# A change to a kernel

A Trainium2 kernel in Tile for eight cores. Each change is traced through the code before it is run; then its result is given, and at the end why.

## The inputs

From the reference program:

~~~python
kernel_name = 'mk_seq_preln_d1_jaxref_r8_a8c573'
_drawn_inputs = setup_float32
def setup_float32(seed: int=0):
    np.random.seed(seed)
    _w = jnp.asarray
    def _L0_attn_setup():
        import jax, jax.numpy as jnp
        import numpy as np
        B, T, E, H = (2, 256, 128, 16)
        D = E // H
        key = jax.random.key(0)
        k = jax.random.split(key, 6)
        return {'x': jax.random.normal(k[0], (B, T, E), dtype=jnp.float32), 'w_att_val': jax.random.normal(k[1], (H, D, D), dtype=jnp.float32) * (6.0 / D) ** 0.5, 'wv_w': jax.random.normal(k[2], (E, E), dtype=jnp.float32) * E ** (-0.5), 'wv_b': jnp.zeros((E,), dtype=jnp.float32), 'out_w': jax.random.normal(k[3], (E, E), dtype=jnp.float32) * E ** (-0.5), 'out_b': jnp.zeros((E,), dtype=jnp.float32)}
    _L0_attn_in = _L0_attn_setup()
    def _L0_ffn_setup():
        import jax, jax.numpy as jnp
        import numpy as np
        B, T, C, E, K, CAP, H = (8, 256, 128, 8, 2, 512, 512)
        key = jax.random.key(0)
        ks = jax.random.split(key, 6)
        s = 0.02
        return {'x': jax.random.normal(ks[0], (B, T, C), jnp.float32), 'rw1': s * jax.random.normal(ks[1], (C, H), jnp.float32), 'rb1': jnp.zeros((H,), jnp.float32), 'rw2': s * jax.random.normal(ks[2], (H, E), jnp.float32), 'rb2': jnp.zeros((E,), jnp.float32), 'ew1': s * jax.random.normal(ks[3], (E, C, H), jnp.float32), 'eb1': jnp.zeros((E, H), jnp.float32), 'ew2': s * jax.random.normal(ks[4], (E, H, C), jnp.float32), 'eb2': jnp.zeros((E, C), jnp.float32)}
    _L0_ffn_in = _L0_ffn_setup()
    _d = {'L0_attn_x': _L0_attn_in['x'], 'L0_attn_w_att_val': _L0_attn_in['w_att_val'], 'L0_attn_wv_w': _L0_attn_in['wv_w'], 'L0_attn_wv_b': _L0_attn_in['wv_b'], 'L0_attn_out_w': _L0_attn_in['out_w'], 'L0_attn_out_b': _L0_attn_in['out_b'], 'L0_ffn_rw1': _L0_ffn_in['rw1'], 'L0_ffn_rb1': _L0_ffn_in['rb1'], 'L0_ffn_rw2': _L0_ffn_in['rw2'], 'L0_ffn_rb2': _L0_ffn_in['rb2'], 'L0_ffn_ew1': _L0_ffn_in['ew1'], 'L0_ffn_eb1': _L0_ffn_in['eb1'], 'L0_ffn_ew2': _L0_ffn_in['ew2'], 'L0_ffn_eb2': _L0_ffn_in['eb2']}
    _x0 = _d['L0_attn_x']
    _d['L0_attn_x'] = jax.random.normal(jax.random.fold_in(jax.random.key(0), 1), (8, 512, 128), dtype=_x0.dtype)
    del _x0
    return _d
def setup_float32(seed=0):
    import zlib
    import numpy as np
    out = dict(_drawn_inputs(seed))
    spreads = {'L0_attn_wv_b': (0.0, 0.1),
     'L0_attn_out_b': (0.0, 0.1),
     'L0_ffn_rb1': (0.0, 0.1),
     'L0_ffn_rb2': (0.0, 0.1),
     'L0_ffn_eb1': (0.0, 0.757),
     'L0_ffn_eb2': (0.0, 0.1)}
    factors = {'L0_ffn_ew1': 2.693}
    for name, (base, spread) in spreads.items():
        noise = np.random.default_rng([zlib.crc32(name.encode()), seed]).standard_normal(out[name].shape)
        drawn = base * np.exp(spread * noise) if base else spread * noise
        out[name] = jnp.asarray(drawn.astype(out[name].dtype))
    for name, factor in factors.items():
        out[name] = (out[name] * factor).astype(out[name].dtype)
    return out
def setup_inputs():
    return {k: jnp.asarray(v).astype(jnp.bfloat16) for k, v in setup_float32(0).items()}
~~~

## The kernel

This version passes the check below.

~~~python
import numpy as np
import ml_dtypes
import concourse.bass as bass
import concourse.tile as tile
from concourse import mybir
from concourse.replica_groups import get_dma_mask_from_physical
from concourse.libnrt import CoreAddress, logical_to_physical_core_id
BF = mybir.dt.bfloat16
F32 = mybir.dt.float32
AF = mybir.ActivationFunctionType
OP = mybir.AluOpType
PSUM = bass.MemoryType.PSUM
def input_shard_spec():
    return {"L0_attn_x": (("core_a", "core_b", "hbm"), None, None)}
def kernel(tc, ins, outs):
    nc = tc.nc
    out = outs[0]
    x_d = ins["L0_attn_x"]
    NCH, NH, D, E, NE, HID = 4, 16, 8, 128, 8, 512
    cmat = np.zeros((128, 256), np.float32)
    cmat[:, 0:128] = np.eye(128)
    cmat[:, 128:256] = np.triu(np.ones((128, 128)), 1)
    cmat_d = nc.inline_tensor(cmat.astype(ml_dtypes.bfloat16), name="cmat")
    rk = np.zeros((8, 8, 128), np.float32)
    for p in range(8):
        rk[p, :p, :] = 1.0
    rk_d = nc.inline_tensor(rk, name="rankmask")
    with (
        tc.tile_pool(name="const", bufs=1) as cp,
        tc.tile_pool(name="pp", bufs=3) as pp,
        tc.tile_pool(name="wk", bufs=2) as wk,
        tc.tile_pool(name="sc", bufs=2, space=PSUM) as scp,
        tc.tile_pool(name="zp", bufs=2, space=PSUM) as zp,
        tc.tile_pool(name="mp", bufs=1, space=PSUM) as mp,
        tc.tile_pool(name="op", bufs=1, space=PSUM) as op_,
    ):
        xt = cp.tile([128, NCH, E], BF, name="xt")
        nc.sync.dma_start(out=xt[:], in_=x_d.rearrange("b (p c) e -> p (b c) e", c=NCH))
        cm = cp.tile([128, 256], BF, name="cm")
        nc.sync.dma_start(out=cm[:], in_=cmat_d[:])
        ident, tri = cm[:, 0:128], cm[:, 128:256]
        wbd = cp.tile([128, 4, 128], BF, name="wbd")
        nc.gpsimd.memset(wbd[:], 0.0)
        watt = ins["L0_attn_w_att_val"].rearrange("(g j) d e -> j d g e", j=4)
        for j in range(4):
            nc.sync.dma_start(out=wbd[32 * j:32 * j + 8, :, 32 * j:32 * j + 8], in_=watt[j])
        wvn = cp.tile([128, 128], BF, name="wvn")
        nc.sync.dma_start(out=wvn[:], in_=ins["L0_attn_wv_w"][:, :])
        won = cp.tile([128, 128], BF, name="won")
        nc.sync.dma_start(out=won[:], in_=ins["L0_attn_out_w"][:, :])
        wvb = cp.tile([128, 1], BF, name="wvb")
        nc.sync.dma_start(out=wvb[:], in_=ins["L0_attn_wv_b"].rearrange("(p o) -> p o", o=1))
        rows = cp.tile([1, 128 + 8], BF, name="rows")
        nc.sync.dma_start(out=rows[:, 0:128], in_=ins["L0_attn_out_b"].rearrange("(o e) -> o e", o=1))
        nc.sync.dma_start(out=rows[:, 128:136], in_=ins["L0_ffn_rb2"].rearrange("(o e) -> o e", o=1))
        outb, rb2 = rows[:, 0:128], rows[:, 128:136]
        wraw = cp.tile([128, 9, HID], BF, name="wraw")
        wlast = cp.tile([128, 9, HID], BF, name="wlast")
        w1 = cp.tile([128, 9, HID], BF, name="w1")
        w2 = cp.tile([128, NE, 4, E], BF, name="w2")
        rw2 = cp.tile([128, 4, NE], BF, name="rw2")
        b2b = cp.tile([128, NE, E], BF, name="b2b")
        rw1_d, ew1_d = ins["L0_ffn_rw1"], ins["L0_ffn_ew1"]
        nc.gpsimd.dma_start(out=wraw[:, 0, :], in_=rw1_d[:, :])
        nc.gpsimd.dma_start(out=wlast[:, 0, :], in_=rw1_d[127:128, :].broadcast_to([128, HID]))
        nc.gpsimd.dma_start(out=wraw[:, 1:9, :], in_=ew1_d.rearrange("e c h -> c e h"))
        nc.gpsimd.dma_start(
            out=wlast[:, 1:9, :],
            in_=ew1_d[:, 127:128, :].rearrange("e c h -> c e h").broadcast_to([128, NE, HID]),
        )
        nc.gpsimd.dma_start(out=rw2[:], in_=ins["L0_ffn_rw2"].rearrange("(j p) e -> p j e", p=128))
        nc.gpsimd.dma_start(out=w2[:], in_=ins["L0_ffn_ew2"].rearrange("e (j p) c -> p e j c", p=128))
        nc.gpsimd.dma_start(
            out=b2b[:],
            in_=ins["L0_ffn_eb2"].rearrange("(o e) c -> o e c", o=1).broadcast_to([128, NE, E]),
        )
        pid = nc.sync.partition_id()
        rmask = cp.tile([8, 128], F32, name="rmask")
        nc.sync.dma_start(out=rmask[:], in_=rk_d[bass.ds(pid, 1)].rearrange("o r m -> (o r) m"))
        cnt_sb = cp.tile([1, 8], F32, name="cnt_sb")
        cnt_all = cp.tile([8, 8], F32, name="cnt_all")
        mine = cp.tile([128, NCH, E], BF, name="mine")
        fin = cp.tile([128, 8, NCH * E], BF, name="fin")
        nc.vector.memset(fin[:].bitcast(mybir.dt.uint32), 0)
        ones_row = cp.tile([1, 128], BF, name="ones_row")
        nc.vector.memset(ones_row[:], 1.0)
        ones_col = cp.tile([128, 1], BF, name="ones_col")
        nc.vector.memset(ones_col[:], 1.0)
        eps = cp.tile([128, 1], F32, name="eps")
        nc.vector.memset(eps[:], 1e-5)
        groups = [list(range(8))]
        with tc.collective(replica_groups=groups, sems=2, shared_outs=[cnt_all[:], fin[:]]) as cc:
            s_cnt, s_fin = cc.sems
            xpad = cp.tile([128, NCH, NH, 32], BF, name="xpad")
            nc.gpsimd.memset(xpad[:].bitcast(mybir.dt.uint32), 0)
            nc.gpsimd.memset(xpad[:, :, :, 8:9], 1.0)
            st = wk.tile([128, NCH, 6], F32, name="st")
            mv = wk.tile([128, NCH, 2], F32, name="mv")
            for c in range(NCH):
                nc.vector.bn_stats(out=st[:, c, :], in_=xt[:, c, :])
            for c in range(NCH):
                nc.vector.bn_aggr(out=mv[:, c, :], in_=st[:, c, :])
            lnv = wk.tile([128, NCH], F32, name="lnv")
            rstd = wk.tile([128, NCH], F32, name="rstd")
            nc.scalar.preload_act_table_set("natural_log_exp_and_others")
            nc.scalar.activation(lnv[:], mv[:, :, 1], AF.Ln, bias=eps[:])
            nc.scalar.activation(rstd[:], lnv[:], AF.Exp, scale=-0.5)
            for c in range(NCH):
                nc.vector.tensor_scalar(
                    out=xpad[:, c, :, 0:8],
                    in0=xt[:, c, :].rearrange("p (h d) -> p h d", d=8),
                    scalar1=mv[:, c, 0:1], scalar2=rstd[:, c:c + 1],
                    op0=OP.subtract, op1=OP.mult,
                )
            xg = cp.tile([128, 4, 512], BF, name="xg")
            xw = cp.tile([128, 4, 512], BF, name="xw")
            scale = 1.0 / float(np.sqrt(8.0))
            def make_group(g):
                t = zp.tile([128, 512], BF, name="z")
                for c in range(NCH):
                    nc.tensor.transpose(t[:, 128 * c:128 * c + 128], xpad[:, c, 4 * g:4 * g + 4, :], ident)
                nc.vector.tensor_copy(out=xg[:, g, :], in_=t[:])
                t2 = zp.tile([128, 512], F32, name="z")
                nc.tensor.matmul(t2[:], lhsT=wbd[:, g, :], rhs=xg[:, g, :], start=True, stop=True)
                if g == 0:
                    nc.scalar.activation(xw[:, g, :], t2[:], AF.Copy, scale=scale)
                else:
                    nc.vector.tensor_scalar(out=xw[:, g, :], in0=t2[:], scalar1=scale, scalar2=None, op0=OP.mult)
            wvT = cp.tile([128, 128], BF, name="wvT")
            woT = cp.tile([128, 128], BF, name="woT")
            xT = cp.tile([128, 512], BF, name="xT")
            vaug = cp.tile([128, NCH, NH, 9], BF, name="vaug")
            xres = cp.tile([128, NCH, E], F32, name="xres")
            nc.gpsimd.memset(vaug[:, :, :, 8:9], 1.0)
            make_group(0)
            t = zp.tile([128, 256], BF, name="z")
            nc.tensor.transpose(t[:, 0:128], wvn[:], ident)
            nc.tensor.transpose(t[:, 128:256], won[:], ident)
            nc.vector.tensor_copy(out=wvT[:], in_=t[:, 0:128])
            nc.vector.tensor_copy(out=woT[:], in_=t[:, 128:256])
            t = zp.tile([128, 512], BF, name="z")
            xn = cp.tile([128, NCH, 128], BF, name="xn")
            nc.gpsimd.tensor_copy(out=xn[:].rearrange("p c (h d) -> p (c h) d", d=8), in_=xpad[:, :, :, 0:8].rearrange("p c h d -> p (c h) d"))
            for c in range(NCH):
                nc.tensor.transpose(t[:, 128 * c:128 * c + 128], xn[:, c, :], ident)
            nc.vector.tensor_copy(out=xT[:], in_=t[:])
            t = zp.tile([128, NCH, NH, 8], F32, name="z")
            for c in range(NCH):
                nc.tensor.matmul(t[:, c, :, :], lhsT=xT[:, 128 * c:128 * c + 128], rhs=wvT[:], start=True, stop=True)
            nc.vector.tensor_copy(out=vaug[:, :, :, 0:8], in_=t[:])
            for g in range(1, 4):
                make_group(g)
            t = zp.tile([128, 128], F32, name="z")
            nc.tensor.matmul(t[:], lhsT=wvb[:].broadcast_to([128, 128]), rhs=woT[:], start=True, stop=False)
            nc.tensor.matmul(t[:], lhsT=ones_row[:], rhs=outb, start=False, stop=True)
            cb = cp.tile([128, 128], F32, name="cb")
            nc.vector.tensor_copy(out=cb[:], in_=t[:])
            for c in range(NCH):
                nc.gpsimd.tensor_tensor(out=xres[:, c, :], in0=xt[:, c, :], in1=cb[:], op=OP.add)
            for i in range(9):
                nc.gpsimd.tensor_tensor(out=w1[:, i, :], in0=wraw[:, i, :], in1=wlast[:, i, :], op=OP.subtract)
            nc.gpsimd.dma_start(out=w1[127:128, 0, :], in_=ins["L0_ffn_rb1"].rearrange("(o h) -> o h", o=1))
            nc.gpsimd.dma_start(out=w1[127:128, 1:9, :], in_=ins["L0_ffn_eb1"].rearrange("(o e) h -> o e h", o=1))
            x1 = cp.tile([128, NCH, E], F32, name="x1")
            x2T = cp.tile([128, NCH, 128], BF, name="x2T")
            yall = cp.tile([128, NCH, NE, E], BF, name="yall")
            mask = cp.tile([128, NCH, NE], BF, name="mask")
            gate = cp.tile([128, NCH, NE], F32, name="gate")
            x2 = [cp.tile([128, 128], BF, name=f"x2_{i}") for i in range(2)]
            for i in range(2):
                nc.gpsimd.memset(x2[i][:, 127:128], 1.0)
            ops_ = {}
            def scores(c, u):
                g, q = divmod(u, 2)
                ps = scp.tile([128, 2, 4, 128], F32, name="s")
                for s in range(4):
                    for jj in range(2):
                        r0 = 32 * (2 * q + jj)
                        nc.tensor.matmul(
                            ps[:, jj, s, :],
                            lhsT=xg[r0:r0 + 9, g, 128 * s:128 * s + 128],
                            rhs=xw[r0:r0 + 9, g, 128 * c:128 * c + 128],
                            start=True, stop=True,
                        )
                pt = pp.tile([128, 2, 4, 128], BF, name="p")
                nc.scalar.activation(pt[:], ps[:], AF.Exp)
                return pt
            def pv(c, u, pt):
                if u == 0:
                    ops_[c] = op_.tile([128, NH, 9], F32, name="o")
                for jj in range(2):
                    h = 2 * u + jj
                    for s in range(4):
                        nc.tensor.matmul(
                            ops_[c][:, h, :], lhsT=pt[:, jj, s, :], rhs=vaug[:, s, h, :],
                            start=(s == 0), stop=(s == 3),
                        )
            def post(c):
                o = ops_[c]
                rz = wk.tile([128, NH, 1], F32, name="rz")
                nc.vector.reciprocal(out=rz[:], in_=o[:, :, 8:9])
                on = wk.tile([128, NH, 8], BF, name="on")
                nc.vector.tensor_tensor(out=on[:], in0=o[:, :, 0:8], in1=rz[:].broadcast_to([128, NH, 8]), op=OP.mult)
                t = zp.tile([128, 128], BF, name="z")
                nc.tensor.transpose(t[:], on[:].rearrange("p h d -> p (h d)"), ident)
                oT = wk.tile([128, 128], BF, name="oT")
                nc.vector.tensor_copy(out=oT[:], in_=t[:])
                t = zp.tile([128, 128], F32, name="z")
                nc.tensor.matmul(t[:], lhsT=oT[:], rhs=woT[:], start=True, stop=True)
                nc.vector.tensor_tensor(out=x1[:, c, :], in0=t[:], in1=xres[:, c, :], op=OP.add)
                st2 = wk.tile([128, 6], F32, name="st2")
                mv2 = wk.tile([128, 2], F32, name="mv2")
                nc.vector.bn_stats(out=st2[:], in_=x1[:, c, :])
                nc.vector.bn_aggr(out=mv2[:], in_=st2[:])
                l2 = wk.tile([128, 1], F32, name="l2")
                r2 = wk.tile([128, 1], F32, name="r2")
                nc.scalar.activation(l2[:], mv2[:, 1:2], AF.Ln, bias=eps[:])
                nc.scalar.activation(r2[:], l2[:], AF.Exp, scale=-0.5)
                xx = x2[c % 2]
                nc.vector.tensor_scalar(
                    out=xx[:, 0:127], in0=x1[:, c, 0:127], scalar1=mv2[:, 0:1], scalar2=r2[:],
                    op0=OP.subtract, op1=OP.mult,
                )
                t = zp.tile([128, 128], BF, name="z")
                nc.tensor.transpose(t[:], xx[:], ident)
                nc.vector.tensor_copy(out=x2T[:, c, :], in_=t[:])
                z = zp.tile([128, 4, 128], F32, name="z")
                for j in range(4):
                    nc.tensor.matmul(z[:, j, :], lhsT=w1[:, 0, 128 * j:128 * j + 128], rhs=x2T[:, c, :], start=True, stop=True)
                hr = wk.tile([128, 4, 128], BF, name="hr")
                nc.vector.tensor_scalar(out=hr[:], in0=z[:], scalar1=0.0, scalar2=None, op0=OP.max)
                lg = zp.tile([128, 8], F32, name="z")
                for j in range(4):
                    nc.tensor.matmul(lg[:], lhsT=hr[:, j, :], rhs=rw2[:, j, :], start=(j == 0), stop=False)
                nc.tensor.matmul(lg[:], lhsT=ones_row[:], rhs=rb2, start=False, stop=True)
                ls = wk.tile([128, 8], F32, name="ls")
                nc.vector.tensor_copy(out=ls[:], in_=lg[:])
                mx = wk.tile([128, 8], F32, name="mx")
                nc.vector.max(out=mx[:], in_=ls[:])
                nc.vector.tensor_scalar(out=mask[:, c, :], in0=ls[:], scalar1=mx[:, 1:2], scalar2=None, op0=OP.is_ge)
                ng = wk.tile([128, 1], F32, name="ng")
                nc.vector.tensor_scalar(out=ng[:], in0=mx[:, 0:1], scalar1=-1.0, scalar2=None, op0=OP.mult)
                ex = wk.tile([128, 8], F32, name="ex")
                nc.scalar.activation(ex[:], ls[:], AF.Exp, bias=ng[:])
                eg = wk.tile([128, 8], F32, name="eg")
                sm = wk.tile([128, 1], F32, name="sm")
                nc.vector.scalar_tensor_tensor(
                    out=eg[:], in0=ls[:], scalar=mx[:, 1:2], in1=ex[:], op0=OP.is_ge, op1=OP.mult, accum_out=sm[:],
                )
                rs = wk.tile([128, 1], F32, name="rs")
                nc.vector.reciprocal(out=rs[:], in_=sm[:])
                nc.vector.tensor_scalar(out=gate[:, c, :], in0=eg[:], scalar1=rs[:], scalar2=None, op0=OP.mult)
            ys = {}
            def ffn(c, e, tail):
                z = zp.tile([128, 4, 128], F32, name="z")
                for j in range(4):
                    nc.tensor.matmul(z[:, j, :], lhsT=w1[:, 1 + e, 128 * j:128 * j + 128], rhs=x2T[:, c, :], start=True, stop=True)
                hh = pp.tile([128, 4, 128], BF, name="h")
                if tail and e % 2 == 0:
                    nc.scalar.activation(hh[:], z[:], AF.Relu)
                else:
                    nc.vector.tensor_scalar(out=hh[:], in0=z[:], scalar1=0.0, scalar2=None, op0=OP.max)
                if e % 4 == 0:
                    ys[c] = mp.tile([128, 4, E], F32, name="m")
                for j in range(4):
                    nc.tensor.matmul(ys[c][:, e % 4, :], lhsT=hh[:, j, :], rhs=w2[:, e, j, :], start=(j == 0), stop=(j == 3))
                if e % 4 == 3:
                    nc.vector.tensor_tensor(out=yall[:, c, e - 3:e + 1, :], in0=ys[c][:], in1=b2b[:, e - 3:e + 1, :], op=OP.add)
            prev = None
            for c in range(NCH):
                for u in range(8):
                    pt = scores(c, u)
                    if prev is not None:
                        pv(*prev)
                        if prev[1] == 7:
                            post(prev[0])
                    prev = (c, u, pt)
                    k = 8 * c + u - 11
                    if 0 <= k:
                        ffn(k // 8, k % 8, False)
            pv(*prev)
            post(3)
            cps = zp.tile([1, 8], F32, name="z")
            for c in range(NCH):
                nc.tensor.matmul(cps[:], lhsT=ones_col[:], rhs=mask[:, c, :], start=(c == 0), stop=(c == 3))
            nc.vector.tensor_copy(out=cnt_sb[:], in_=cps[:])
            inc = cc.remote_dma_broadcast_einops(cnt_all[:], cnt_sb[:], remote_sem=s_cnt, repeat="R p c -> S (R p) c")
            cc.wait_inc(s_cnt, inc, acquire=[cnt_all[:]])
            for k in range(21, 32):
                ffn(k // 8, k % 8, True)
            po = op_.tile([128, NCH, NE], F32, name="o")
            for cq in range(NCH):
                nc.tensor.matmul(
                    po[:], lhsT=tri, rhs=mask[:, cq:cq + 1, :].broadcast_to([128, NCH, NE]), start=(cq == 0), stop=False,
                )
            for cq in range(NCH):
                for c in range(cq + 1, NCH):
                    nc.tensor.matmul(po[:, c, :], lhsT=ident, rhs=mask[:, cq, :], start=False, stop=False)
            for c in range(NCH):
                nc.tensor.matmul(po[:, c, :], lhsT=rmask[:], rhs=cnt_all[:], start=False, stop=(c == 3))
            gk = wk.tile([128, NCH, NE], F32, name="gk")
            nc.vector.scalar_tensor_tensor(out=gk[:], in0=po[:], scalar=512.0, in1=gate[:], op0=OP.is_lt, op1=OP.mult)
            for c in range(NCH):
                acc = wk.tile([128, E], F32, name="acc")
                nc.vector.scalar_tensor_tensor(
                    out=acc[:], in0=yall[:, c, 0, :], scalar=gk[:, c, 0:1], in1=x1[:, c, :], op0=OP.mult, op1=OP.add)
                for e in range(1, NE):
                    last = e == NE - 1
                    nxt = mine[:, c, :] if last else wk.tile([128, E], F32, name="acc")[:]
                    nc.vector.scalar_tensor_tensor(
                        out=nxt, in0=yall[:, c, e, :], scalar=gk[:, c, e:e + 1], in1=acc[:] if e == 1 else cur,
                        op0=OP.mult, op1=OP.add)
                    cur = nxt
            for arm in tc.SwitchCoreId([mybir.EngineType.Pool], n=128):
                r = arm.logical % 8
                if r == 0:
                    total = 0
                    for q in range(1, 8):
                        sender = logical_to_physical_core_id(arm.logical + q, 0)
                        total += bin(get_dma_mask_from_physical(sender, arm.pa.phys)).count("1")
                    cc.wait_inc(s_fin, total, acquire=[fin[:]])
                else:
                    tgt = CoreAddress.from_physical(logical_to_physical_core_id(arm.logical - r, 0))
                    tp = logical_to_physical_core_id(arm.logical - r, 0)
                    cc.remote_dma(
                        fin[:, r, :], mine[:].rearrange("p c e -> p (c e)"), remote_sem=s_fin,
                        pid=tgt.pnc, routing_id=tgt.rid,
                        dma_engine_mask=get_dma_mask_from_physical(arm.pa.phys, tp),
                    )
            ov = out.rearrange("b (p c) e -> p b (c e)", c=NCH)
            nc.sync.dma_start(out=ov[:, 0, :], in_=mine[:].rearrange("p c e -> p (c e)"))
            nc.sync.dma_start(out=ov[:, 1:8, :], in_=fin[:, 1:8, :])
~~~

## The check

Each version is built for the chip and then run in the instruction-level simulator with its race detector on. The run must end, and the outputs must be finite and agree with the reference within bounds. A version can fail by a data race, a semaphore race, a deadlock, NaN or inf, wrong values, a read of memory that it has not written, or a refusal by the build. The simulator fills memory that was never written with NaN and refuses most reads of bytes that still belong to an earlier tile. Tile gives a tile its slot at its first write; tiles of one tag take their slots in the order in which the code first writes them, while other ready work may be reordered; a deadlock over slots is found when the kernel is built.

## Change 1, to the kernel above

~~~diff
--- before.py
+++ after.py
@@ -25,75 +25,83 @@
     for p in range(8):
         rk[p, :p, :] = 1.0
     rk_d = nc.inline_tensor(rk, name="rankmask")
+    SCALE = 1.0 / float(np.sqrt(8.0))
+    groups = [list(range(8))]
     with (
         tc.tile_pool(name="const", bufs=1) as cp,
-        tc.tile_pool(name="pp", bufs=3) as pp,
+        tc.tile_pool(name="pp", bufs=6) as pp,
+        tc.tile_pool(name="hp", bufs=4) as hp,
         tc.tile_pool(name="wk", bufs=2) as wk,
-        tc.tile_pool(name="sc", bufs=2, space=PSUM) as scp,
-        tc.tile_pool(name="zp", bufs=2, space=PSUM) as zp,
+        tc.tile_pool(name="sc", bufs=5, space=PSUM) as scp,
+        tc.tile_pool(name="zp", bufs=1, space=PSUM) as zp,
         tc.tile_pool(name="mp", bufs=1, space=PSUM) as mp,
         tc.tile_pool(name="op", bufs=1, space=PSUM) as op_,
     ):
         xt = cp.tile([128, NCH, E], BF, name="xt")
-        nc.sync.dma_start(out=xt[:], in_=x_d.rearrange("b (p c) e -> p (b c) e", c=NCH))
         cm = cp.tile([128, 256], BF, name="cm")
-        nc.sync.dma_start(out=cm[:], in_=cmat_d[:])
-        ident, tri = cm[:, 0:128], cm[:, 128:256]
         wbd = cp.tile([128, 4, 128], BF, name="wbd")
-        nc.gpsimd.memset(wbd[:], 0.0)
-        watt = ins["L0_attn_w_att_val"].rearrange("(g j) d e -> j d g e", j=4)
-        for j in range(4):
-            nc.sync.dma_start(out=wbd[32 * j:32 * j + 8, :, 32 * j:32 * j + 8], in_=watt[j])
         wvn = cp.tile([128, 128], BF, name="wvn")
-        nc.sync.dma_start(out=wvn[:], in_=ins["L0_attn_wv_w"][:, :])
         won = cp.tile([128, 128], BF, name="won")
-        nc.sync.dma_start(out=won[:], in_=ins["L0_attn_out_w"][:, :])
         wvb = cp.tile([128, 1], BF, name="wvb")
-        nc.sync.dma_start(out=wvb[:], in_=ins["L0_attn_wv_b"].rearrange("(p o) -> p o", o=1))
-        rows = cp.tile([1, 128 + 8], BF, name="rows")
-        nc.sync.dma_start(out=rows[:, 0:128], in_=ins["L0_attn_out_b"].rearrange("(o e) -> o e", o=1))
-        nc.sync.dma_start(out=rows[:, 128:136], in_=ins["L0_ffn_rb2"].rearrange("(o e) -> o e", o=1))
-        outb, rb2 = rows[:, 0:128], rows[:, 128:136]
+        outb = cp.tile([1, 128], BF, name="outb")
+        rb2b = cp.tile([128, NE], BF, name="rb2b")
         wraw = cp.tile([128, 9, HID], BF, name="wraw")
         wlast = cp.tile([128, 9, HID], BF, name="wlast")
         w1 = cp.tile([128, 9, HID], BF, name="w1")
         w2 = cp.tile([128, NE, 4, E], BF, name="w2")
         rw2 = cp.tile([128, 4, NE], BF, name="rw2")
         b2b = cp.tile([128, NE, E], BF, name="b2b")
+        rmask = cp.tile([8, 128], F32, name="rmask")
+        ident, tri = cm[:, 0:128], cm[:, 128:256]
         rw1_d, ew1_d = ins["L0_ffn_rw1"], ins["L0_ffn_ew1"]
-        nc.gpsimd.dma_start(out=wraw[:, 0, :], in_=rw1_d[:, :])
-        nc.gpsimd.dma_start(out=wlast[:, 0, :], in_=rw1_d[127:128, :].broadcast_to([128, HID]))
-        nc.gpsimd.dma_start(out=wraw[:, 1:9, :], in_=ew1_d.rearrange("e c h -> c e h"))
-        nc.gpsimd.dma_start(
+        xpad = cp.tile([128, NCH, NH, 32], BF, name="xpad")
+        nc.gpsimd.memset(wbd[:].bitcast(mybir.dt.uint32), 0)
+        nc.gpsimd.memset(xpad[:].bitcast(mybir.dt.uint32), 0)
+        nc.gpsimd.memset(xpad[:, :, :, 8:9], 1.0)
+        nc.sync.dma_start(out=xt[:], in_=x_d.rearrange("b (p c) e -> p (b c) e", c=NCH))
+        nc.scalar.dma_start(out=cm[:], in_=cmat_d[:])
+        nc.scalar.dma_start(out=wvn[:], in_=ins["L0_attn_wv_w"][:, :])
+        watt = ins["L0_attn_w_att_val"].rearrange("(g j) d e -> j d g e", j=4)
+        for j in range(4):
+            nc.sync.dma_start(out=wbd[32 * j:32 * j + 8, :, 32 * j:32 * j + 8], in_=watt[j])
+        nc.sync.dma_start(out=won[:], in_=ins["L0_attn_out_w"][:, :])
+        nc.sync.dma_start(out=wvb[:], in_=ins["L0_attn_wv_b"].rearrange("(p o) -> p o", o=1))
+        nc.sync.dma_start(out=outb[:], in_=ins["L0_attn_out_b"].rearrange("(o e) -> o e", o=1))
+        nc.sync.dma_start(out=wraw[:, 0, :], in_=rw1_d[:, :])
+        nc.sync.dma_start(out=wlast[:, 0, :], in_=rw1_d[127:128, :].broadcast_to([128, HID]))
+        nc.sync.dma_start(out=wraw[:, 1:9, :], in_=ew1_d.rearrange("e c h -> c e h"))
+        nc.sync.dma_start(
             out=wlast[:, 1:9, :],
             in_=ew1_d[:, 127:128, :].rearrange("e c h -> c e h").broadcast_to([128, NE, HID]),
         )
-        nc.gpsimd.dma_start(out=rw2[:], in_=ins["L0_ffn_rw2"].rearrange("(j p) e -> p j e", p=128))
-        nc.gpsimd.dma_start(out=w2[:], in_=ins["L0_ffn_ew2"].rearrange("e (j p) c -> p e j c", p=128))
-        nc.gpsimd.dma_start(
+        nc.sync.dma_start(out=rw2[:], in_=ins["L0_ffn_rw2"].rearrange("(j p) e -> p j e", p=128))
+        nc.sync.dma_start(
+            out=rb2b[:], in_=ins["L0_ffn_rb2"].rearrange("(o e) -> o e", o=1).broadcast_to([128, NE]))
+        nc.sync.dma_start(out=w2[:], in_=ins["L0_ffn_ew2"].rearrange("e (j p) c -> p e j c", p=128))
+        nc.sync.dma_start(
             out=b2b[:],
             in_=ins["L0_ffn_eb2"].rearrange("(o e) c -> o e c", o=1).broadcast_to([128, NE, E]),
         )
         pid = nc.sync.partition_id()
-        rmask = cp.tile([8, 128], F32, name="rmask")
         nc.sync.dma_start(out=rmask[:], in_=rk_d[bass.ds(pid, 1)].rearrange("o r m -> (o r) m"))
         cnt_sb = cp.tile([1, 8], F32, name="cnt_sb")
         cnt_all = cp.tile([8, 8], F32, name="cnt_all")
         mine = cp.tile([128, NCH, E], BF, name="mine")
         fin = cp.tile([128, 8, NCH * E], BF, name="fin")
-        nc.vector.memset(fin[:].bitcast(mybir.dt.uint32), 0)
         ones_row = cp.tile([1, 128], BF, name="ones_row")
+        ones_col = cp.tile([128, 1], BF, name="ones_col")
+        eps = cp.tile([128, 1], F32, name="eps")
+        vaug = cp.tile([128, NCH, NH, 9], BF, name="vaug")
+        x2 = [cp.tile([128, 128], BF, name=f"x2_{i}") for i in range(2)]
+        nc.vector.memset(eps[:], 1e-5)
         nc.vector.memset(ones_row[:], 1.0)
-        ones_col = cp.tile([128, 1], BF, name="ones_col")
         nc.vector.memset(ones_col[:], 1.0)
-        eps = cp.tile([128, 1], F32, name="eps")
-        nc.vector.memset(eps[:], 1e-5)
-        groups = [list(range(8))]
-        with tc.collective(replica_groups=groups, sems=2, shared_outs=[cnt_all[:], fin[:]]) as cc:
+        nc.gpsimd.memset(vaug[:, :, :, 8:9], 1.0)
+        for i in range(2):
+            nc.gpsimd.memset(x2[i][:, 127:128], 1.0)
+        nc.scalar.preload_act_table_set("natural_log_exp_and_others")
+        with tc.collective(replica_groups=groups, sems=2, shared_outs=[cnt_all[:], fin[:]]) as cc, tc.manual_schedule():
             s_cnt, s_fin = cc.sems
-            xpad = cp.tile([128, NCH, NH, 32], BF, name="xpad")
-            nc.gpsimd.memset(xpad[:].bitcast(mybir.dt.uint32), 0)
-            nc.gpsimd.memset(xpad[:, :, :, 8:9], 1.0)
             st = wk.tile([128, NCH, 6], F32, name="st")
             mv = wk.tile([128, NCH, 2], F32, name="mv")
             for c in range(NCH):
@@ -102,116 +110,92 @@
                 nc.vector.bn_aggr(out=mv[:, c, :], in_=st[:, c, :])
             lnv = wk.tile([128, NCH], F32, name="lnv")
             rstd = wk.tile([128, NCH], F32, name="rstd")
-            nc.scalar.preload_act_table_set("natural_log_exp_and_others")
             nc.scalar.activation(lnv[:], mv[:, :, 1], AF.Ln, bias=eps[:])
             nc.scalar.activation(rstd[:], lnv[:], AF.Exp, scale=-0.5)
+            xn = cp.tile([128, NCH, E], BF, name="xn")
             for c in range(NCH):
                 nc.vector.tensor_scalar(
-                    out=xpad[:, c, :, 0:8],
-                    in0=xt[:, c, :].rearrange("p (h d) -> p h d", d=8),
-                    scalar1=mv[:, c, 0:1], scalar2=rstd[:, c:c + 1],
+                    out=xpad[:, c, :, 0:8], in0=xt[:, c, :].rearrange("p (h d) -> p h d", d=8),
+                    scalar1=mv[:, c, 0:1], scalar2=rstd[:, c:c + 1], op0=OP.subtract, op1=OP.mult,
+                )
+                nc.gpsimd.tensor_scalar(
+                    out=xn[:, c, :], in0=xt[:, c, :], scalar1=mv[:, c, 0:1], scalar2=rstd[:, c:c + 1],
                     op0=OP.subtract, op1=OP.mult,
                 )
+            nc.gpsimd.memset(fin[:].bitcast(mybir.dt.uint32), 0)
             xg = cp.tile([128, 4, 512], BF, name="xg")
             xw = cp.tile([128, 4, 512], BF, name="xw")
-            scale = 1.0 / float(np.sqrt(8.0))
-            def make_group(g):
-                t = zp.tile([128, 512], BF, name="z")
-                for c in range(NCH):
-                    nc.tensor.transpose(t[:, 128 * c:128 * c + 128], xpad[:, c, 4 * g:4 * g + 4, :], ident)
-                nc.vector.tensor_copy(out=xg[:, g, :], in_=t[:])
-                t2 = zp.tile([128, 512], F32, name="z")
-                nc.tensor.matmul(t2[:], lhsT=wbd[:, g, :], rhs=xg[:, g, :], start=True, stop=True)
-                if g == 0:
-                    nc.scalar.activation(xw[:, g, :], t2[:], AF.Copy, scale=scale)
-                else:
-                    nc.vector.tensor_scalar(out=xw[:, g, :], in0=t2[:], scalar1=scale, scalar2=None, op0=OP.mult)
             wvT = cp.tile([128, 128], BF, name="wvT")
             woT = cp.tile([128, 128], BF, name="woT")
             xT = cp.tile([128, 512], BF, name="xT")
-            vaug = cp.tile([128, NCH, NH, 9], BF, name="vaug")
             xres = cp.tile([128, NCH, E], F32, name="xres")
-            nc.gpsimd.memset(vaug[:, :, :, 8:9], 1.0)
-            make_group(0)
-            t = zp.tile([128, 256], BF, name="z")
-            nc.tensor.transpose(t[:, 0:128], wvn[:], ident)
-            nc.tensor.transpose(t[:, 128:256], won[:], ident)
-            nc.vector.tensor_copy(out=wvT[:], in_=t[:, 0:128])
-            nc.vector.tensor_copy(out=woT[:], in_=t[:, 128:256])
-            t = zp.tile([128, 512], BF, name="z")
-            xn = cp.tile([128, NCH, 128], BF, name="xn")
-            nc.gpsimd.tensor_copy(out=xn[:].rearrange("p c (h d) -> p (c h) d", d=8), in_=xpad[:, :, :, 0:8].rearrange("p c h d -> p (c h) d"))
-            for c in range(NCH):
-                nc.tensor.transpose(t[:, 128 * c:128 * c + 128], xn[:, c, :], ident)
-            nc.vector.tensor_copy(out=xT[:], in_=t[:])
-            t = zp.tile([128, NCH, NH, 8], F32, name="z")
-            for c in range(NCH):
-                nc.tensor.matmul(t[:, c, :, :], lhsT=xT[:, 128 * c:128 * c + 128], rhs=wvT[:], start=True, stop=True)
-            nc.vector.tensor_copy(out=vaug[:, :, :, 0:8], in_=t[:])
-            for g in range(1, 4):
-                make_group(g)
-            t = zp.tile([128, 128], F32, name="z")
-            nc.tensor.matmul(t[:], lhsT=wvb[:].broadcast_to([128, 128]), rhs=woT[:], start=True, stop=False)
-            nc.tensor.matmul(t[:], lhsT=ones_row[:], rhs=outb, start=False, stop=True)
             cb = cp.tile([128, 128], F32, name="cb")
-            nc.vector.tensor_copy(out=cb[:], in_=t[:])
-            for c in range(NCH):
-                nc.gpsimd.tensor_tensor(out=xres[:, c, :], in0=xt[:, c, :], in1=cb[:], op=OP.add)
-            for i in range(9):
-                nc.gpsimd.tensor_tensor(out=w1[:, i, :], in0=wraw[:, i, :], in1=wlast[:, i, :], op=OP.subtract)
-            nc.gpsimd.dma_start(out=w1[127:128, 0, :], in_=ins["L0_ffn_rb1"].rearrange("(o h) -> o h", o=1))
-            nc.gpsimd.dma_start(out=w1[127:128, 1:9, :], in_=ins["L0_ffn_eb1"].rearrange("(o e) h -> o e h", o=1))
             x1 = cp.tile([128, NCH, E], F32, name="x1")
             x2T = cp.tile([128, NCH, 128], BF, name="x2T")
             yall = cp.tile([128, NCH, NE, E], BF, name="yall")
             mask = cp.tile([128, NCH, NE], BF, name="mask")
             gate = cp.tile([128, NCH, NE], F32, name="gate")
-            x2 = [cp.tile([128, 128], BF, name=f"x2_{i}") for i in range(2)]
-            for i in range(2):
-                nc.gpsimd.memset(x2[i][:, 127:128], 1.0)
-            ops_ = {}
-            def scores(c, u):
-                g, q = divmod(u, 2)
-                ps = scp.tile([128, 2, 4, 128], F32, name="s")
+            ob = op_.tile([128, 512], F32, name="o")
+            o_r = ob[:, 0:144].rearrange("p (h d) -> p h d", d=9)
+            hop_a = ob[:, 144:208].bitcast(BF)
+            hop_b = ob[:, 256:384]
+            hop_c = ob[:, 384:392]
+            def group_t(g, pool, name):
+                t = pool.tile([128, 512], BF, name=name)
+                for c in range(NCH):
+                    nc.tensor.transpose(t[:, 128 * c:128 * c + 128], xpad[:, c, 4 * g:4 * g + 4, :], ident)
+                nc.vector.tensor_copy(out=xg[:, g, :], in_=t[:])
+            def xw_chunk(c, g0, pool, name, act):
+                n = 4 - g0 if g0 else (1 if c == 0 else 4)
+                t = pool.tile([128, 4, 128], F32, name=name)
+                for g in range(g0, g0 + n):
+                    nc.tensor.matmul(
+                        t[:, g, :], lhsT=wbd[:, g, :], rhs=xg[:, g, 128 * c:128 * c + 128], start=True, stop=True)
+                gs, cs = slice(g0, g0 + n), slice(128 * c, 128 * c + 128)
+                if act:
+                    nc.scalar.activation(xw[:, gs, cs], t[:, gs, :], AF.Copy)
+                else:
+                    nc.vector.tensor_copy(out=xw[:, gs, cs], in_=t[:, gs, :])
+            pss, pts = {}, {}
+            def burst(p):
+                c, g = divmod(p, 4)
+                for j in range(4):
+                    pss[4 * p + j] = scp.tile([128, 4, 128], F32, name="s")
+                for js in ((0, 0), (1, 0), (2, 0), (0, 1), (1, 1), (2, 1), (0, 2), (1, 2), (2, 2), (3, 0),
+                           (0, 3), (1, 3), (2, 3), (3, 1), (3, 2), (3, 3)):
+                    j, s = js
+                    nc.tensor.matmul(
+                        pss[4 * p + j][:, s, :],
+                        lhsT=xg[32 * j:32 * j + 32, g, 128 * s:128 * s + 128],
+                        rhs=xw[32 * j:32 * j + 32, g, 128 * c:128 * c + 128],
+                        start=True, stop=True,
+                    )
+            def expo(m):
+                pt = pts[m] = pp.tile([128, 4, 128], BF, name="p")
+                nc.scalar.activation(pt[:], pss.pop(m)[:], AF.Exp, scale=SCALE)
+            def pv(m):
+                h = m % 16
+                pt = pts.pop(m)
                 for s in range(4):
-                    for jj in range(2):
-                        r0 = 32 * (2 * q + jj)
-                        nc.tensor.matmul(
-                            ps[:, jj, s, :],
-                            lhsT=xg[r0:r0 + 9, g, 128 * s:128 * s + 128],
-                            rhs=xw[r0:r0 + 9, g, 128 * c:128 * c + 128],
-                            start=True, stop=True,
-                        )
-                pt = pp.tile([128, 2, 4, 128], BF, name="p")
-                nc.scalar.activation(pt[:], ps[:], AF.Exp)
-                return pt
-            def pv(c, u, pt):
-                if u == 0:
-                    ops_[c] = op_.tile([128, NH, 9], F32, name="o")
-                for jj in range(2):
-                    h = 2 * u + jj
-                    for s in range(4):
-                        nc.tensor.matmul(
-                            ops_[c][:, h, :], lhsT=pt[:, jj, s, :], rhs=vaug[:, s, h, :],
-                            start=(s == 0), stop=(s == 3),
-                        )
+                    nc.tensor.matmul(
+                        o_r[:, h, :], lhsT=pt[:, s, :], rhs=vaug[:, s, h, :], start=(s == 0), stop=(s == 3))
             def post(c):
-                o = ops_[c]
                 rz = wk.tile([128, NH, 1], F32, name="rz")
-                nc.vector.reciprocal(out=rz[:], in_=o[:, :, 8:9])
+                nc.vector.reciprocal(out=rz[:], in_=o_r[:, :, 8:9])
                 on = wk.tile([128, NH, 8], BF, name="on")
-                nc.vector.tensor_tensor(out=on[:], in0=o[:, :, 0:8], in1=rz[:].broadcast_to([128, NH, 8]), op=OP.mult)
-                t = zp.tile([128, 128], BF, name="z")
-                nc.tensor.transpose(t[:], on[:].rearrange("p h d -> p (h d)"), ident)
+                nc.vector.tensor_tensor(out=on[:], in0=o_r[:, :, 0:8], in1=rz[:].broadcast_to([128, NH, 8]), op=OP.mult)
+                yield
+                nc.tensor.transpose(hop_a, on[:].rearrange("p h d -> p (h d)"), ident)
                 oT = wk.tile([128, 128], BF, name="oT")
-                nc.vector.tensor_copy(out=oT[:], in_=t[:])
-                t = zp.tile([128, 128], F32, name="z")
-                nc.tensor.matmul(t[:], lhsT=oT[:], rhs=woT[:], start=True, stop=True)
-                nc.vector.tensor_tensor(out=x1[:, c, :], in0=t[:], in1=xres[:, c, :], op=OP.add)
+                nc.vector.tensor_copy(out=oT[:], in_=hop_a)
+                yield
+                nc.tensor.matmul(hop_b, lhsT=oT[:], rhs=woT[:], start=True, stop=True)
+                nc.vector.tensor_tensor(out=x1[:, c, :], in0=hop_b, in1=xres[:, c, :], op=OP.add)
                 st2 = wk.tile([128, 6], F32, name="st2")
                 mv2 = wk.tile([128, 2], F32, name="mv2")
                 nc.vector.bn_stats(out=st2[:], in_=x1[:, c, :])
                 nc.vector.bn_aggr(out=mv2[:], in_=st2[:])
+                yield
                 l2 = wk.tile([128, 1], F32, name="l2")
                 r2 = wk.tile([128, 1], F32, name="r2")
                 nc.scalar.activation(l2[:], mv2[:, 1:2], AF.Ln, bias=eps[:])
@@ -221,27 +205,28 @@
                     out=xx[:, 0:127], in0=x1[:, c, 0:127], scalar1=mv2[:, 0:1], scalar2=r2[:],
                     op0=OP.subtract, op1=OP.mult,
                 )
-                t = zp.tile([128, 128], BF, name="z")
-                nc.tensor.transpose(t[:], xx[:], ident)
-                nc.vector.tensor_copy(out=x2T[:, c, :], in_=t[:])
+                yield
+                nc.tensor.transpose(hop_a, xx[:], ident)
+                nc.vector.tensor_copy(out=x2T[:, c, :], in_=hop_a)
+                yield
                 z = zp.tile([128, 4, 128], F32, name="z")
                 for j in range(4):
                     nc.tensor.matmul(z[:, j, :], lhsT=w1[:, 0, 128 * j:128 * j + 128], rhs=x2T[:, c, :], start=True, stop=True)
                 hr = wk.tile([128, 4, 128], BF, name="hr")
                 nc.vector.tensor_scalar(out=hr[:], in0=z[:], scalar1=0.0, scalar2=None, op0=OP.max)
-                lg = zp.tile([128, 8], F32, name="z")
-                for j in range(4):
-                    nc.tensor.matmul(lg[:], lhsT=hr[:, j, :], rhs=rw2[:, j, :], start=(j == 0), stop=False)
-                nc.tensor.matmul(lg[:], lhsT=ones_row[:], rhs=rb2, start=False, stop=True)
+                yield
+                for j in range(4):
+                    nc.tensor.matmul(hop_c, lhsT=hr[:, j, :], rhs=rw2[:, j, :], start=(j == 0), stop=(j == 3))
                 ls = wk.tile([128, 8], F32, name="ls")
-                nc.vector.tensor_copy(out=ls[:], in_=lg[:])
+                nc.vector.tensor_tensor(out=ls[:], in0=hop_c, in1=rb2b[:], op=OP.add)
                 mx = wk.tile([128, 8], F32, name="mx")
                 nc.vector.max(out=mx[:], in_=ls[:])
                 nc.vector.tensor_scalar(out=mask[:, c, :], in0=ls[:], scalar1=mx[:, 1:2], scalar2=None, op0=OP.is_ge)
-                ng = wk.tile([128, 1], F32, name="ng")
-                nc.vector.tensor_scalar(out=ng[:], in0=mx[:, 0:1], scalar1=-1.0, scalar2=None, op0=OP.mult)
+                df = wk.tile([128, 8], F32, name="df")
+                nc.gpsimd.tensor_scalar(out=df[:], in0=ls[:], scalar1=mx[:, 0:1], scalar2=None, op0=OP.subtract)
+                yield
                 ex = wk.tile([128, 8], F32, name="ex")
-                nc.scalar.activation(ex[:], ls[:], AF.Exp, bias=ng[:])
+                nc.scalar.activation(ex[:], df[:], AF.Exp)
                 eg = wk.tile([128, 8], F32, name="eg")
                 sm = wk.tile([128, 1], F32, name="sm")
                 nc.vector.scalar_tensor_tensor(
@@ -249,49 +234,121 @@
                 )
                 rs = wk.tile([128, 1], F32, name="rs")
                 nc.vector.reciprocal(out=rs[:], in_=sm[:])
-                nc.vector.tensor_scalar(out=gate[:, c, :], in0=eg[:], scalar1=rs[:], scalar2=None, op0=OP.mult)
-            ys = {}
-            def ffn(c, e, tail):
-                z = zp.tile([128, 4, 128], F32, name="z")
+                nc.gpsimd.tensor_scalar(out=gate[:, c, :], in0=eg[:], scalar1=rs[:], scalar2=None, op0=OP.mult)
+            hhs, ys = {}, {}
+            def l1(i, pool, name, act):
+                c, e = divmod(i, 8)
+                z = pool.tile([128, 4, 128], F32, name=name)
                 for j in range(4):
                     nc.tensor.matmul(z[:, j, :], lhsT=w1[:, 1 + e, 128 * j:128 * j + 128], rhs=x2T[:, c, :], start=True, stop=True)
-                hh = pp.tile([128, 4, 128], BF, name="h")
-                if tail and e % 2 == 0:
+                hh = hhs[i] = hp.tile([128, 4, 128], BF, name="h")
+                if act:
                     nc.scalar.activation(hh[:], z[:], AF.Relu)
                 else:
                     nc.vector.tensor_scalar(out=hh[:], in0=z[:], scalar1=0.0, scalar2=None, op0=OP.max)
+            def l2(i, pool, name):
+                c, e = divmod(i, 8)
                 if e % 4 == 0:
-                    ys[c] = mp.tile([128, 4, E], F32, name="m")
+                    ys[c] = pool.tile([128, 4, E], F32, name=name)
+                hh = hhs.pop(i)
                 for j in range(4):
                     nc.tensor.matmul(ys[c][:, e % 4, :], lhsT=hh[:, j, :], rhs=w2[:, e, j, :], start=(j == 0), stop=(j == 3))
                 if e % 4 == 3:
                     nc.vector.tensor_tensor(out=yall[:, c, e - 3:e + 1, :], in0=ys[c][:], in1=b2b[:, e - 3:e + 1, :], op=OP.add)
-            prev = None
-            for c in range(NCH):
-                for u in range(8):
-                    pt = scores(c, u)
-                    if prev is not None:
-                        pv(*prev)
-                        if prev[1] == 7:
-                            post(prev[0])
-                    prev = (c, u, pt)
-                    k = 8 * c + u - 11
-                    if 0 <= k:
-                        ffn(k // 8, k % 8, False)
-            pv(*prev)
-            post(3)
-            cps = zp.tile([1, 8], F32, name="z")
-            for c in range(NCH):
-                nc.tensor.matmul(cps[:], lhsT=ones_col[:], rhs=mask[:, c, :], start=(c == 0), stop=(c == 3))
-            nc.vector.tensor_copy(out=cnt_sb[:], in_=cps[:])
+            group_t(0, scp, "s")
+            xw_chunk(0, 0, scp, "s", True)
+            group_t(1, mp, "m")
+            burst(0)
+            expo(0)
+            t = zp.tile([128, 512], BF, name="z")
+            for c in range(NCH):
+                nc.tensor.transpose(t[:, 128 * c:128 * c + 128], xn[:, c, :], ident)
+            nc.vector.tensor_copy(out=xT[:], in_=t[:])
+            t = mp.tile([128, 256], BF, name="m")
+            nc.tensor.transpose(t[:, 0:128], wvn[:], ident)
+            nc.tensor.transpose(t[:, 128:256], won[:], ident)
+            nc.vector.tensor_copy(out=wvT[:], in_=t[:, 0:128])
+            nc.vector.tensor_copy(out=woT[:], in_=t[:, 128:256])
+            group_t(2, zp, "z")
+            group_t(3, mp, "m")
+            xw_chunk(0, 1, zp, "z", False)
+            t = mp.tile([128, NCH, NH, 8], F32, name="m")
+            for c in range(NCH):
+                nc.tensor.matmul(t[:, c, :, :], lhsT=xT[:, 128 * c:128 * c + 128], rhs=wvT[:], start=True, stop=True)
+            nc.vector.tensor_copy(out=vaug[:, :, :, 0:8], in_=t[:])
+            nc.gpsimd.tensor_tensor(out=w1[:, 0, :], in0=wraw[:, 0, :], in1=wlast[:, 0, :], op=OP.subtract)
+            nc.sync.dma_start(out=w1[127:128, 0, :], in_=ins["L0_ffn_rb1"].rearrange("(o h) -> o h", o=1))
+            for i in range(1, 9):
+                nc.gpsimd.tensor_tensor(out=w1[:, i, :], in0=wraw[:, i, :], in1=wlast[:, i, :], op=OP.subtract)
+            nc.sync.dma_start(out=w1[127:128, 1:9, :], in_=ins["L0_ffn_eb1"].rearrange("(o e) h -> o e h", o=1))
+            def setup_res():
+                nc.tensor.matmul(hop_b, lhsT=wvb[:].broadcast_to([128, 128]), rhs=woT[:], start=True, stop=False)
+                nc.tensor.matmul(hop_b, lhsT=ones_row[:], rhs=outb[:], start=False, stop=True)
+                nc.vector.tensor_copy(out=cb[:], in_=hop_b)
+                for c in range(NCH):
+                    nc.gpsimd.tensor_tensor(out=xres[:, c, :], in0=xt[:, c, :], in1=cb[:], op=OP.add)
+            HOPS = (2, 3, 6, 8, 9, 12, 14)
+            gens = {}
+            n1 = n2 = 0
+            done1 = {}
+            for m in range(64):
+                for c in list(gens):
+                    if m - (16 * c + 15) in HOPS:
+                        next(gens[c], None)
+                if m + 1 < 64:
+                    expo(m + 1)
+                pv(m)
+                if m % 16 == 15:
+                    gens[m // 16] = post(m // 16)
+                    next(gens[m // 16])
+                if m % 4 == 1 and m // 4 + 1 < 16:
+                    burst(m // 4 + 1)
+                if m == 4:
+                    setup_res()
+                if m in (6, 8, 10):
+                    xw_chunk(m // 2 - 2, 0, zp, "z", False)
+                if n2 < n1 and done1[n2] <= m:
+                    l2(n2, mp, "m")
+                    n2 += 1
+                if m >= 25 and m % 8 in (0, 3, 6) and m % 16 != 8 and 16 * (n1 // 8 + 1) + 9 <= m:
+                    l1(n1, zp, "z", False)
+                    done1[n1] = m + 3
+                    n1 += 1
+            gen = gens[3]
+            ybank = [0]
+            def unit(act):
+                nonlocal n1, n2
+                if n1 < 32:
+                    l1(n1, scp, "s", act)
+                    n1 += 1
+                while n2 < n1 - 2 or (n1 == 32 and n2 < 32):
+                    if n2 % 4 == 0:
+                        ybank[0] ^= 1
+                    l2(n2, *((mp, "m") if ybank[0] else (zp, "z")))
+                    n2 += 1
+                    if n2 >= n1 - 1 and n1 < 32:
+                        break
+            for hop in range(7):
+                next(gen, None)
+                for _ in range(2 if hop in (0, 1, 2) else 1):
+                    if n1 < 24:
+                        unit(hop != 4)
+            while n1 < 24:
+                unit(True)
+            for _ in gen:
+                pass
+            cps = ob[0:1, 400:408]
+            for c in range(NCH):
+                nc.tensor.matmul(cps, lhsT=ones_col[:], rhs=mask[:, c, :], start=(c == 0), stop=(c == 3))
+            nc.vector.tensor_copy(out=cnt_sb[:], in_=cps)
             inc = cc.remote_dma_broadcast_einops(cnt_all[:], cnt_sb[:], remote_sem=s_cnt, repeat="R p c -> S (R p) c")
             cc.wait_inc(s_cnt, inc, acquire=[cnt_all[:]])
-            for k in range(21, 32):
-                ffn(k // 8, k % 8, True)
-            po = op_.tile([128, NCH, NE], F32, name="o")
+            while n1 < 32:
+                unit(n1 % 2 == 0)
+            po = ob[:, 0:32].rearrange("p (c e) -> p c e", e=8)
             for cq in range(NCH):
                 nc.tensor.matmul(
-                    po[:], lhsT=tri, rhs=mask[:, cq:cq + 1, :].broadcast_to([128, NCH, NE]), start=(cq == 0), stop=False,
+                    po, lhsT=tri, rhs=mask[:, cq:cq + 1, :].broadcast_to([128, NCH, NE]), start=(cq == 0), stop=False,
                 )
             for cq in range(NCH):
                 for c in range(cq + 1, NCH):
@@ -299,7 +356,7 @@
             for c in range(NCH):
                 nc.tensor.matmul(po[:, c, :], lhsT=rmask[:], rhs=cnt_all[:], start=False, stop=(c == 3))
             gk = wk.tile([128, NCH, NE], F32, name="gk")
-            nc.vector.scalar_tensor_tensor(out=gk[:], in0=po[:], scalar=512.0, in1=gate[:], op0=OP.is_lt, op1=OP.mult)
+            nc.vector.scalar_tensor_tensor(out=gk[:], in0=po, scalar=512.0, in1=gate[:], op0=OP.is_lt, op1=OP.mult)
             for c in range(NCH):
                 acc = wk.tile([128, E], F32, name="acc")
                 nc.vector.scalar_tensor_tensor(
~~~

### Trace

1. The diff, hunk by hunk.
 - Pools: `pp` goes 3→6, `hp` is new with 4, `sc` is 5 one-bank slots, and `zp`, `mp`, `op` have 1 each.
 - Loads: most move to `nc.sync`, two to `nc.scalar`; `outb` and `rb2b` replace `rows`; the memsets of `xpad`, `vaug` and `x2` move ahead of the collective.
 - `tc.manual_schedule()` is added around the body.
 - Setup: `xn` comes from a Pool `tensor_scalar`; `fin` is zeroed on Pool; one tile `ob` holds `o_r`, `hop_a`, `hop_b`, `hop_c`, later `cps` and `po`.
 - Scores: `burst` uses K=32 and four one-bank tiles; the scale moves into `expo`.
 - `post` becomes a generator; `l1`/`l2` split the FFN; a 64-trip loop and a tail with `unit` follow.

2. PSUM space. An `s` tile is 4·128·4 = 2048 bytes, one bank. The pools take 5+1+1+1 = 8 banks, and the Trainium skill gives 8 banks per partition, so the sum fits exactly.

3. Do the K=32 scores still mean the same? `xpad` is zeroed, column 8 is one, and columns 0 to 7 come from `tensor_scalar`. `wbd` is nonzero only in 8×8 blocks, so `xw` rows 8 to 31 of each block are zero. The additional rows contribute 0. `scale=SCALE` in `expo` supplies the factor dropped from the `xw` evacuations. The value is kept.

4. Row tiles in `burst`. Rows `32*j` are distinct row tiles, and each j writes its own `pss[4 * p + j]`, hence its own bank. Different row tiles never share a bank at once, since reuse waits for the `expo` that reads the earlier tile.

5. `s` slots. Two setup tiles come first, then four from `burst(0)`; the sixth takes the bank that `group_t(0)`'s copy frees. At m=1 `expo(2)` has been issued, so only pss 3 stays live and `burst(1)` needs 4: 1+4 = 5. At m=4p+1 the same count holds. At m=61 the guard `m // 4 + 1 < 16` stops it. `pp` has 6 slots for at most two live tiles in code order. No cycle here.

6. `xw` chunks before use. `xw_chunk(0,0)` gives group 0 and `xw_chunk(0,1)` gives groups 1 to 3 of c=0. At m=6, 8, 10 the index `m // 2 - 2` is 1, 2, 3. `burst(4)` at m=13 first reads c=1. Each is written earlier.

7. `ob` as a shared bank. Columns: `o_r` 0–143, `hop_a` 144–207 (64 fp32 are 128 bf16), `hop_b` 256–383, `hop_c` 384–391, `cps` 400–407, without overlap. A `start=True` clears bits over the whole bank, but each accumulating group (`pv` four matmuls, `setup_res` two, `hop_c` four, `cps` four, `po` fourteen) is consecutive in the code, and the data of finished groups remain. `po` reuses columns 0–31 after the last `post` has read them. As one tile, its cross-engine accesses are tracked and serialized by bank.

8. Operands. `ls` takes `hop_c` from PSUM and `rb2b` from SBUF, one PSUM input. Pool's `df`, `gate`, `xn` operands are all SBUF. `l2 = wk.tile(...)` inside `post` is local there and does not hide the function `l2` elsewhere. `w1[127:128]` is overwritten after the subtractions, a tracked write over a write.

9. The generator count. `post` has seven yields; the first `next` reaches yield 1, and seven `HOPS` finish it. For c=0 they fall at m=17, 18, 21, 23, 24, 27, 29. `x2T` is written at 23 and `l1(0)` comes at m=27. In the loop the router's `z` at m=24, 40, 56 is evacuated into `hr` in the same hop, and `l2` there uses only `mp`. The single `z` slot is free at each of these points.

10. State at loop end. `l1` fires for m = 27, 30, 32, 35, 38, 43, 46, 48, 51, 54, 59, 62 (40 and 56 excluded by `m % 16 != 8`), so n1 = 12. `done1` is m+3, so `l2(10)` runs at 62 and unit 11 is due at 65. Thus n2 = 11, and `ys[1]` in `mp` waits for its fourth part.

11. The tail by hand, `ybank` starting at 0. Hop 0 runs two units: n1=13 with no `l2`, then n1=14 and `l2(11)` completes the `m` tile. Hop 1: n2=12 flips `ybank` to 1, `l2(12, mp)`; then `l2(13)`. Hop 2: `l2(14)`, `l2(15)`, n1=18, n2=16. Hop 3 runs the `x2T` part of `post(3)`, then one unit: n1=19, `n2 < n1 - 2` is 16<17, `n2 % 4 == 0` flips `ybank` to 0, and `l2(16, zp, "z")` allocates `ys[2]` in the only `z` slot. n2=17, so the loop ends there.

12. Can hop 4 get a slot? The fifth `next` in the tail resumes after yield 5: `z = zp.tile([128, 4, 128], F32, name="z")` and four router matmuls. `zp` has `bufs=1`. The held tile `ys[2]` is released only after `l2(19)` and the `yall` add under `if e % 4 == 3`. `l2(17)` is issued by the unit after this `next`, and 18 and 19 by later hops, all on TensorE.

13. Does something let 17 to 19 run first? Their inputs (`x2T` of c=2, `w1`, `w2`) do not depend on the router, so a reordering scheduler could issue them ahead. But the region is under `tc.manual_schedule()`, whose interleaving of generators and bursts makes sense only if the code order is the issue order. Its definition is not printed. In code order TensorE stands at the router matmul waiting for a release that needs TensorE instructions behind it: a cycle, with no timing dependence.

14. Remaining places. `cnt_all` is acquired before `po`; `fin`, listed in `shared_outs`, is zeroed in the code before the later remote writes. The final exchange is not altered by the diff.

15. Weighing. Spaces, the shared `ob` bank and the score tiles close. The one fault is the `z` slot: `l2(16)` opens a four-part tile in `zp` at hop 3 and the router of `post(3)` requests the same slot at hop 4. The forecast is a slot deadlock found when the kernel is built; the remaining doubt is whether manual scheduling permits TensorE work to move.

Verdict before the run: it deadlocks (chance of passing: 10 in 100).

### Result

The version deadlocked.

~~~text
concourse.bass_interp.DeadlockException: Deadlock detected!
Tile z_1374 (needed by I-1375, InstMatmult from kernel.py::214) is waiting for a slot of tag 'z' (without tag= or offset=, a tile's tag is its name) of pool 'zp' (bufs=1); all of that tag's slots are held by z_1369.
If the tiles on a line above must be live at the same time, raise bufs= for their tag or give some of them another tag.
Core 0, ins I-1376, InstMatmult from kernel.py::214 deadlocked waiting for instruction I-1375, InstMatmult from kernel.py::214 to start in instruction I-1376
Core 0, ins I-1377, InstMatmult from kernel.py::214 deadlocked waiting for instruction I-1376, InstMatmult from kernel.py::214 to start in instruction I-1377
Core 0, ins I-1380, InstTensorScalarPtr from kernel.py::216 deadlocked waiting for instruction I-1376, InstMatmult from kernel.py::214 to complete in instruction I-1380
Core 0, ins I-1380, InstTensorScalarPtr from kernel.py::216 deadlocked waiting for instruction I-1378, InstMatmult from kernel.py::214 to complete in instruction I-1380
Core 0, ins I-1380, InstTensorScalarPtr from kernel.py::216 deadlocked waiting for instruction 
~~~

## Trying a fix

Steps 11 and 12 found this fault: z_1374, needed by I-1375 (line 214), is the router tile of `post(3)`, and its holder z_1369 is `ys[2]`, opened by `l2(16)`. `ybank = [0]` gives `zp` that quartet; the repair starts the alternation the other way.

~~~diff
--- before.py
+++ after.py
@@ -316,5 +316,5 @@
                     n1 += 1
             gen = gens[3]
-            ybank = [0]
+            ybank = [1]
             def unit(act):
                 nonlocal n1, n2
~~~

Parts 12 to 15 now use `zp`, opening in hop 1 and closing in hop 2; parts 16 to 19 use `mp`, so hop 4 finds `z` free. Part 20 opens `zp` after hop 6. Each bank's previous quartet ends before its next, and no space is added. The remaining risk is what the deadlock hid: the ordering of the Pool memset of `fin` inside the collective, and router choices altered by the changed score rounding. Chance of passing: 83 in 100.

The patched version passed the check.

The pass confirms that the tail now builds and runs without a slot cycle, with values within bounds; the patched version was not run on a chip. It does not show that `z_1369` is `ys[2]`, which the try read from the count, as the message names no tile variable. The patch cures the fault: it only swaps which quartets use `zp` and `mp`, adds no tile and gives up no part of the change.

## Why change 1 failed

The deciding rule is that a slot passes to the next tile of its tag only after the last use of the tile that holds it, and here the last use, the `yall` add on VectorE, needs `l2(17)` to `l2(19)`, which stand behind the waiting matmul in TensorE's order. That the tag has one slot and that another tile holds it is in the message's own line about `bufs=1` and held slots. Before the change `zp` had two slots, and `ffn` made `ys` in `mp` only, so no tile filled over several steps could hold a `z` slot.

On a chip. The build stops while the instructions are being ordered, so no program exists and nothing reaches a chip.

The trace in hindsight. Steps 10 to 12 decided it: the count at loop end, the flip in hop 3 and the request in hop 4. Recounted, these numbers hold, as do the router points m = 24, 40 and 56 of step 9. Step 13 rested on `tc.manual_schedule()`, whose definition is not printed; the message confirms the wait but not how that mode orders the queue. Step 14 closed the Pool zeroing of `fin` without tracing its order against the peers' writes; the patched version keeps that line, so its pass answers the question for the simulator only.

To carry over. When a tile that several later steps fill is placed in a one-slot tag shared with a generator's tile, run the interleaving by hand, tail included, and check that the slot's last reader is issued before the next request for that tag.
